# A change to a kernel

A Trainium2 kernel in raw Bass. Each change is traced through the code before it is run; then its result is given, and at the end why.

## The inputs

The reference program's inputs, by name, type and shape:

~~~text
dense_ctx: float32 [2048, 16]
ids: int32 [2048, 40]
tbl_0: float32 [125000, 64]
tbl_1: float32 [1000, 64]
tbl_2: float32 [12500, 64]
tbl_3: float32 [1000, 64]
tbl_4: float32 [125000, 64]
tbl_5: float32 [1250, 64]
tbl_6: float32 [125000, 64]
tbl_7: float32 [1250, 64]
tbl_8: float32 [1000, 64]
tbl_9: float32 [1000, 64]
tbl_10: float32 [1000, 64]
tbl_11: float32 [1000, 64]
tbl_12: float32 [1000, 64]
tbl_13: float32 [1000, 64]
tbl_14: float32 [1000, 64]
tbl_15: float32 [1250, 64]
tbl_16: float32 [1250, 64]
tbl_17: float32 [12500, 64]
tbl_18: float32 [1000, 64]
tbl_19: float32 [1000, 64]
tbl_20: float32 [1250, 64]
tbl_21: float32 [1000, 64]
tbl_22: float32 [1000, 64]
tbl_23: float32 [1250, 64]
tbl_24: float32 [12500, 64]
tbl_25: float32 [12500, 64]
tbl_26: float32 [12500, 64]
tbl_27: float32 [1250, 64]
tbl_28: float32 [1000, 64]
tbl_29: float32 [1000, 64]
tbl_30: float32 [12500, 64]
tbl_31: float32 [1250, 64]
tbl_32: float32 [12500, 64]
tbl_33: float32 [1250, 64]
tbl_34: float32 [1250, 64]
tbl_35: float32 [1250, 64]
tbl_36: float32 [1250, 64]
tbl_37: float32 [1250, 64]
tbl_38: float32 [1250, 64]
tbl_39: float32 [1250, 64]
W_top1: float32 [796, 512]
b_top1: float32 [512]
W_top2: float32 [512, 256]
b_top2: float32 [256]
W_top3: float32 [256, 1]
L0_rec_W: float32 [780, 64, 64]
~~~

## The kernel

This version passes the check below. Parts that the changes do not touch are left out, as marked.

~~~python
import concourse.bass as bass
from concourse import mybir
from contextlib import ExitStack
import itertools
BATCH, FIELDS, DIM = 2048, 40, 64
PAIRS = FIELDS * (FIELDS - 1) // 2
DENSE, H1, H2 = 16, 512, 256
P = 128
CB = 512
CHUNKS = BATCH // CB
SUB = CB // P
T = FIELDS // 2
FT = 4
FF = 2 * FT
KEPT = 6
MORE = range(2 * FT, 2 * KEPT)
FIRST_X = 30
XS = range(FIRST_X, FIRST_X + (T - 2 * FT) // 2)
KIND = (0, 0, 1, 1)
ROW_REST = 4
ROW_RING = 3
REDUCE_LAG = 3
VECTOR_RING = 3
VECTOR_EVERY = 5
VECTOR_SPACE = 10
POOL_RING = 2
POOL_EVERY = (4, 4, 4, 2)
LEVELS = (32, 16, 8, 4, 2, 1)
MADE = (2, 3)
MADE_FIELDS = range(2 * MADE[0], 2 * MADE[1] + 2)
CHOICES, CHOICE_ROWS = 8, 125
TABLE_PARTS = ((0, 112), (112, CHOICE_ROWS))
FIELD_ORDER = [0, 1, 2, 3, 8, 9, 10, 11, 4, 5, 6, 7] + list(range(12, FIELDS))
TILE = 32
TILES = P // TILE
SUMB = 2
PRING = 6
LAG = 4
UBUF = 3
GRING = 3
SLOT = 4
WRING = 7
PIECE_RING = 3
HUBS = (FT, KEPT)
SWAPS = (T, T + 1)
HUB_OF = dict(zip(SWAPS, HUBS))
ROLES = {FT: KEPT, FT + 1: KEPT + 1, KEPT: FT, KEPT + 1: FT + 1, SWAPS[0]: SWAPS[1]}
EARLY = 9
SINGLE = range(4, 10)
EARLY_EVERY = 2
ZTWO = 2
EMB_RING = 12
TSTEPS = T // 2
M1, M2 = H1 // P, H2 // P
TOP_GROUPS = M1 + M2 + 1
TOP_FIRST = 20
TOP_EVERY = 19
TURN_LAG = 8
HOLD = 2
TRANSPOSE_LEAD = 2
LANDING = (11, 17, 18, 18)
FIRST_PART = 44
FIRST_STEPS = 2
CHUNK_STEPS = {1: (115, 3.9), 2: (277, 4.9), 3: (477, 4.9)}
POOL_FROM = 275
def pair(i, j):
    return i * FIELDS - i * (i + 1) // 2 + (j - i - 1)
def pair_of(a, b):
    return pair(*sorted((FIELD_ORDER[a], FIELD_ORDER[b])))
def field(t, half):
    return 2 * HUB_OF[t] + 1 - half if t in HUB_OF else 2 * t + half
def make_columns(kind):
    hub, swap = HUBS[0], SWAPS[0]
    columns = []
    for t in range(hub + 1, T):
        new = [("col", k, t) for k in range(hub + 1, t) if kind == 0 or t < 2 * FT or k not in (KEPT, KEPT + 1)]
        if t % 4 == 3:
            first = len(columns) % 2
            s = t - 3
            own = s == hub
            halves = [("half", s, s + 1, s + 1 if own else hub, hub), ("half", s + 2, s + 3, swap, swap)]
            low = [(s + 2, s + 1), (s + 3, s + 3)] if own else [(s + 1, s), (s + 2, s + 1), (s + 3, s + 3)]
            high = [(s + 1, s + 2), (s + 2, s + 3)] if own else [(s, s), (s + 1, s + 2), (s + 2, s + 3)]
            hubs = [("hub",) + x + y + (hub,) for x, y in zip(low, high)]
            new = new[:first] + halves + hubs + new[first:]
        columns += new
    if kind:
        columns = [x[:1] + tuple(ROLES.get(t, t) for t in x[1:]) for x in columns]
    return columns
def banks_of(step):
    return step[1:3] if step[0] == "half" else (step[5], step[5]) if step[0] == "hub" else (step[2], step[2])
def moving(step, h, e):
    if step[0] == "half":
        return step[1 + h] if h != e else step[3 + h]
    return step[1 + 2 * h + e] if step[0] == "hub" else step[1]
def fields_of(step, h, e):
    return field(moving(step, h, e), h), field(banks_of(step)[h], e)
RUNS = {0: (((6, 0, 5), (4, 5, 6), (6, 6, 8)), ((7, 0, 6), (5, 6, 8))),
        1: (((4, 0, 4), (2, 4, 5), (0, 5, 6), (2, 6, 8)), ((5, 0, 4), (3, 4, 6), (1, 6, 8)))}
AGAINST = {0: range(FF), 1: [f % FT for f in range(FF)]}
for j, x in enumerate(XS):
    a, b = 2 * FT + 2 * j, 2 * FT + 2 * j + 1
    RUNS[x] = tuple(((2 * a + h, 0, len(MORE)), (2 * b + h, len(MORE), FF)) for h in (0, 1))
    AGAINST[x] = [*MORE, *MORE]
ROW_TILES = list(range(FT, T)) + [0, 1]
ALL_ROWS = ROW_TILES + list(XS)
def runs_of(t):
    return RUNS[t] if t in RUNS else tuple(((2 * t + h, 0, FF),) for h in (0, 1))
def row_pairs(t):
    out, seen = [], set()
    for runs in runs_of(t):
        for at, first, last in runs:
            for f in AGAINST.get(t, range(FF))[first:last]:
                new = f != at and (at, f) not in seen and (f, at) not in seen and (t not in RUNS or f < at or f == at + 1)
                seen.add((at, f))
                out.append((at, f) if new else None)
    return out
def tiles_used(step):
    if step[0] == "two":
        return tiles_used(step[1]) + tiles_used(step[2])
    if step[0] == "row":
        return sorted({at // 2 for runs in runs_of(step[1]) for at, _, _ in runs})
    tiles = {*banks_of(step), *(moving(step, h, e) for h in (0, 1) for e in (0, 1))}
    return sorted({HUB_OF.get(t, t) for t in tiles})
def make_row_steps(kind):
    tiles = [1, 0]
    for t in range(FT, T):
        tiles.append(t)
        if kind and t > 2 * FT and t % 2:
            tiles.append(XS[(t - 2 * FT) // 2])
    return [("row", t, s) for t in tiles for s in range(SUB)]
COLUMN_STEPS = [make_columns(kind) for kind in (0, 1)]
ROW_STEPS = [make_row_steps(kind) for kind in (0, 1)]
N_COLUMNS = [len(x) for x in COLUMN_STEPS]
PARTS = 2
def make_whole(kind):
    steps, rows = [], list(ROW_STEPS[kind])
    count = len(rows)
    every = (N_COLUMNS[kind] - ROW_REST) / count
    for m, step in enumerate(COLUMN_STEPS[kind]):
        while rows and m >= (count - len(rows)) * every:
            assert max(tiles_used(rows[0])) <= max(max(tiles_used(x)) for x in COLUMN_STEPS[kind][:m + 1])
            steps.append(rows.pop(0))
        steps.append(step)
    assert not rows
    return steps
# ... lines 147 to 160 left out
def spread(columns, rows):
    every = (len(columns) + 1) / (len(rows) + 1)
    out = []
    for m in range(len(columns) + 1):
        count = len(rows) if m == len(columns) else min(len(rows), int((m + 1) / every))
        out += rows[sum(x[0] == "row" for x in out):count]
        out += columns[m:m + 1]
    return out
FIRST = make_first()
N = len(FIRST)
STEPS = [FIRST] + [make_whole(kind) for kind in KIND[1:]]
assert all(len(x) == N for x in STEPS)
COLUMNS = [[n for n, s in enumerate(steps) if s[0] != "row"] for steps in STEPS]
ROWS = [[n for n, s in enumerate(steps) if s[0] == "row"] for steps in STEPS]
COLUMN_COUNT = [N_COLUMNS[kind] for kind in KIND]
assert [len(x) for x in COLUMNS] == COLUMN_COUNT
COLUMNS_BEFORE = [sum(COLUMN_COUNT[:c]) for c in range(CHUNKS)]
GROUPS = 2
LAST_GROUP = GROUPS - 1
ROW_BLOCK = 2 * GROUPS
ROW_BLOCKS = -(-len(ALL_ROWS) * 2 * FF // P)
ZG = ROW_BLOCK + ROW_BLOCKS
H2_BLOCK = 2
DENSE_AT = len(ROW_TILES) * 2 * FF
def parts(c):
    return range(PARTS) if c == 0 else range(1)
def samples(c, q):
    width = CB // len(parts(c))
    return slice(q * width, (q + 1) * width)
def blocks_of(c, q):
    count = SUB // len(parts(c))
    return range(q * count, (q + 1) * count)
def part_of(c, n):
    return n * len(parts(c)) // N
def stream(c, q):
    return q if c == 0 else PARTS - 1 + c
STREAMS = stream(CHUNKS - 1, 0) + 1
assert all(count % SLOT == 0 for count in N_COLUMNS)
STREAM_KINDS = [KIND[c] for c in range(CHUNKS) for _ in parts(c)]
SLOTS = [(kind, x) for kind in STREAM_KINDS for x in range(N_COLUMNS[kind] // SLOT)]
FIRST_SLOT = [sum(N_COLUMNS[kind] // SLOT for kind in STREAM_KINDS[:x]) for x in range(STREAMS)]
def given_slot(x):
    kind, at = SLOTS[x]
    return kind * N_COLUMNS[0] // SLOT + at
def column_of(c, n):
    return len(parts(c)) * COLUMNS[c].index(n) % COLUMN_COUNT[c]
def slot_of(c, n):
    return FIRST_SLOT[stream(c, part_of(c, n))] + column_of(c, n) // SLOT
def make_pieces():
    out = []
    for c in range(CHUNKS):
        for n in ROWS[c]:
            x = stream(c, part_of(c, n)), STEPS[c][n][1]
            if x not in out:
                out.append(x)
    return out
PIECES = make_pieces()
PIECE = {x: i for i, x in enumerate(PIECES)}
def piece_of(c, n):
    return PIECE[stream(c, part_of(c, n)), STEPS[c][n][1]]
SLOT_DONE = {slot_of(c, n): c * N + n for c in range(CHUNKS) for n in COLUMNS[c]}
PIECE_DONE = {piece_of(c, n): c * N + n for c in range(CHUNKS) for n in ROWS[c]}
def make_loads():
    out = [(SLOT_DONE.get(x - WRING, -1), 2 * x / WRING, "slot", x) for x in range(len(SLOTS))]
    out += [(PIECE_DONE.get(x - PIECE_RING, -1), 2 * x / PIECE_RING - 1, "piece", x) for x in range(len(PIECES))]
    return [x[2:] for x in sorted(out)]
LOADS = make_loads()
Z_FIRST = (0, P // 2)
assert Z_FIRST[1] % (SUMB * PARTS) == 0
def group_at(m):
    return max(g for g in range(GROUPS) if Z_FIRST[g] <= m)
def make_places(kind):
    out, count = [], [0] * GROUPS
    for m in range(N_COLUMNS[kind]):
        g = group_at(m)
        sums = []
        for halves in (((0, 0), (0, 1)), ((1, 0), (1, 1))):
            k = count[g]
            count[g] += 1
            sums += [(h, e, e, k % TILES, k // TILES) for h, e in halves]
        out.append(sums)
    assert max(count) <= P
    return out
PLACES = [make_places(kind) for kind in (0, 1)]
Z_LAST = {}
for kind in (0, 1):
    for m, sums in enumerate(PLACES[kind]):
        for h, e, bank, cg, r in sums:
            Z_LAST[kind, group_at(m), bank, cg] = m, h, e
ROWS_SUMMED = max(TILE * cg + r + 1 for m, sums in enumerate(PLACES[1]) if group_at(m) for _, _, _, cg, r in sums)
FREE_ROWS = P - ROWS_SUMMED
assert 2 * FREE_ROWS >= DENSE
def rows_summed(c, g):
    return ROWS_SUMMED if KIND[c] and g == LAST_GROUP else P
def make_batches():
    out = []
    for c in range(CHUNKS):
        width = len(parts(c))
        batches = []
        for q in parts(c):
            for g in range(GROUPS):
                end = Z_FIRST[g + 1] if g < LAST_GROUP else COLUMN_COUNT[c]
                for m in range(Z_FIRST[g], end, SUMB * width):
                    batches.append((q, g, range(m, min(m + SUMB * width, end))))
        out.append(batches)
    return out
BATCHES = make_batches()
SUMS_BEFORE = [sum(len(BATCHES[x]) for x in range(c)) for c in range(CHUNKS)]
def last_product(c, j):
    q, _, columns = BATCHES[c][j]
    return (q * COLUMN_COUNT[c] + columns[-1]) // len(parts(c))
PRODUCT_SUMMED = {}
# ... lines 273 to 276 left out
Z_GROUPS = {}
for c in range(CHUNKS):
    for j, (q, g, _) in enumerate(BATCHES[c]):
        Z_GROUPS[c, g, q] = j
Z_ORDER = list(Z_GROUPS)
TOPS = [(1, m) for m in range(M1)] + [(2, m) for m in range(M2)] + [(3, 0)]
assert len(TOPS) == TOP_GROUPS
def make_needs():
    needs = {}
    for c in range(CHUNKS):
        for n, s in enumerate(STEPS[c]):
            for t in tiles_used(s):
                needs.setdefault((c, part_of(c, n), t // 2), n)
    return needs
NEEDS = make_needs()
def make_emb_last():
    out = {}
    for c in range(CHUNKS):
        for n, step in enumerate(STEPS[c]):
            for t in tiles_used(step):
                out[c, t // 2] = c * N + n
    return out
EMB_LAST = make_emb_last()
def emb_at(c, t):
    return (c * TSTEPS + t // 2) % EMB_RING * 2 + t % 2
def emb_before(c, i):
    x = c * TSTEPS + i - EMB_RING
    return EMB_LAST[divmod(x, TSTEPS)] if x >= 0 else None
def reduced_in(c, which):
    return sum(x < (c + 1) * N for x in which)
def issue_step(c, q, f, s):
    if c == 0 and q == 0:
        return 0
    f += blocks_of(c, q).index(s) / len(blocks_of(c, q))
    i, j = int(f // 4), f % 4
    here = NEEDS[c, q, i]
    before = NEEDS[c, q, i - 1] if i else here - 4
    in_time = c * N + before + j * (here - before) / 4 - 14
    begin, every = CHUNK_STEPS[c] if c else (FIRST_PART, FIRST_STEPS)
    steady = begin + every * f
    return max(1, int(min(in_time, steady)))
def tiles_at(c, t, q):
    return range(t, t + (1 if (c, q) == (0, 0) and t in SINGLE else 2))
def make_transposes():
    out = []
    for c in range(CHUNKS):
        for q in parts(c):
            new, t = [], 0
            while t < T:
                new.append((c, t, q))
                t += len(tiles_at(c, t, q))
            out += sorted(new, key=lambda x: x != (0, MADE[0], 0))
    return out
TRANSPOSES = make_transposes()
TURN_OF = {(c, x, q): n for n, (c, t, q) in enumerate(TRANSPOSES) for x in tiles_at(c, t, q)}
def turned(c, step, q):
    return max(TURN_OF[c, t, q] for t in tiles_used(step))
def make_transpose_steps():
    out = []
    for c, t, q in TRANSPOSES:
        i = t // 2
        need = c * N + min(n for n, s in enumerate(STEPS[c]) if part_of(c, n) == q and {*tiles_at(c, t, q)} & {*tiles_used(s)})
        if c == 0 and q == 0:
            at = max(need - TRANSPOSE_LEAD, 0)
        else:
            issued = issue_step(c, q, 4 * i + 3, blocks_of(c, q)[-1])
            at = min(need - TRANSPOSE_LEAD, issued + LANDING[c])
            if emb_before(c, i) is not None:
                at = max(at, emb_before(c, i) + 2)
# ... lines 346 to 348 left out
TRANSPOSE_STEPS = make_transpose_steps()
def make_top_steps():
    out = []
    for c in range(1, CHUNKS):
        at = [x for x, *_ in TRANSPOSE_STEPS if c * N + TOP_FIRST <= x < (c + 1) * N - TOP_EVERY][:TOP_GROUPS]
        while len(at) < TOP_GROUPS:
            at.append(at[-1] + TOP_EVERY)
        out += at
    return out
TOP_STEPS = make_top_steps()
def make_reducers():
    rows = [c * N + n for c in range(CHUNKS) for n in ROWS[c]]
    early = [x for x in rows if x < N // PARTS and max(tiles_used(FIRST[x])) <= EARLY]
    on_vector = set(early[EARLY_EVERY - 1::EARLY_EVERY])
    on_vector.update([x for x in rows if x < N and x not in early][VECTOR_EVERY - 1::VECTOR_EVERY])
    for at in TOP_STEPS:
        on_vector.update([x for x in rows if x < at and x // N == at // N][-VECTOR_RING:])
    on_pool = set()
    for c, every in enumerate(POOL_EVERY):
        others = [x for x in rows if x >= POOL_FROM and x // N == c and x not in on_vector]
        on_pool.update(others[every - 1::every])
    return [x for x in rows if x not in on_vector and x not in on_pool], sorted(on_vector), sorted(on_pool)
ON_SCALAR, ON_VECTOR, ON_POOL = make_reducers()
def make_gathers():
    order, rings, counts = [], {}, {}
    filled = {}
    for c in range(CHUNKS):
        for q in parts(c):
            for t in range(T):
                if (c, q) == (0, 0) and t in MADE:
                    continue
                place = ("first", t)
                if t >= KEPT:
                    rings[c, q, t] = len(rings)
                    place = ("ring", rings[c, q, t] % GRING)
                filled[place] = filled.get(place, 0) + 2 * len(blocks_of(c, q))
                counts[c, q, t] = filled[place]
                order.append((c, q, t))
    return order, rings, counts
GATHERS, RING_USE, GATHERED = make_gathers()
RING_ORDER = list(RING_USE)
def make_order():
    out = []
    transposes = list(TRANSPOSE_STEPS)
    sums = [(c, j) for c in range(CHUNKS) for j in range(len(BATCHES[c]))]
    reduces, turns = [], []
    def add_sum():
        at, j = sums.pop(0)
        out.append(("sum", at, j))
        q, g, _ = BATCHES[at][j]
        if Z_GROUPS[at, g, q] == j:
            out.append(("copy z", at, g, q))
    for c in range(CHUNKS):
        for n in range(N):
            while transposes and transposes[0][0] <= c * N + n:
                out.append(("transpose",) + transposes.pop(0)[1:])
                if out[-1][1:] == (0, 0, 0):
                    out.append(("back",))
            if c * N + n in TOP_STEPS:
                out.append(("top", c - 1, TOP_STEPS.index(c * N + n) % TOP_GROUPS))
            out.append(("pairs", c, n))
            if n in ROWS[c]:
                at = c * N + n
                visits = [x for x in TOP_STEPS if at < x <= at + VECTOR_SPACE and x // N == c]
                reduces.append((min(visits) - 1 if at in ON_VECTOR and visits else at + REDUCE_LAG, c, n))
                reduces.sort()
            while reduces and reduces[0][0] <= c * N + n:
                _, at, r = reduces.pop(0)
                out.append(("reduce", at, r))
                if c * N + n >= at * N + ROWS[at][-1] and not any(x[1] == at for x in reduces):
                    turns += [(c * N + n + (x + 1) * TURN_LAG, at, x) for x in (0, 1)]
            while turns and turns[0][0] <= c * N + n:
                out.append(("turn",) + turns.pop(0)[1:])
            while sums and sums[0][0] * N + COLUMNS[sums[0][0]][last_product(*sums[0])] + LAG <= c * N + n:
                add_sum()
    out += [("reduce", at, r) for _, at, r in reduces]
    while sums:
        add_sum()
    if reduces:
        turns += [(0, CHUNKS - 1, x) for x in (0, 1)]
    out += [("turn",) + turn[1:] for turn in turns]
    out += [("top", CHUNKS - 1, group) for group in range(TOP_GROUPS)]
    return out
def make_room(order):
    out, held, ahead = [], [], []
    for i, o in enumerate(order):
        if o[0] == "reduce" and o[1] * N + o[2] in ON_SCALAR:
            steps, j = 0, i + 1
            while j < len(order) and steps < HOLD and order[j][0] not in ("transpose", "top", "turn", "copy z"):
                steps += order[j][0] == "pairs"
                j += 1
            if held or j < len(order) and steps < HOLD and order[j][0] != "turn":
                held.append(o)
                continue
        if o[0] == "turn":
            out += held
            held = []
        out.append(o)
        if o[0] in ("transpose", "top", "copy z") and (i + 1 == len(order) or order[i + 1][0] != "top"):
            out += held
            held = []
    return out + held
ORDER = make_room(make_order())
def make_pool_order():
    out = [(issue_step(c, q, 2 * t + e, s), "gather", c, q, t, e, s)
           for c, q, t in GATHERS for e in (0, 1) for s in blocks_of(c, q)]
    for x in ON_POOL:
        place = max([i for i, o in enumerate(out) if o[0] <= x + 1], default=-1) + 1
        out.insert(place, (x + 1, "reduce", x))
    return [o[1:] for o in out]
POOL_ORDER = make_pool_order()
USES = [o for o in ORDER if o[0] in ("pairs", "transpose", "back", "turn", "top")]
BUFFER = {o: i % UBUF for i, o in enumerate(USES)}
BEFORE = {o: USES[i - UBUF] if i >= UBUF else None for i, o in enumerate(USES)}
Z_COPIES = [o[1:] if o[0] == "copy z" else (o[1], ROW_BLOCK + 2 * o[2], 0) for o in ORDER if o[0] in ("copy z", "turn")]
Z_COPY = {x: i + 1 for i, x in enumerate(Z_COPIES)}
def pair_tower(nc, ids, first_ids, tables, w_pairs, w_rows, dense, dense_rows, w1, b1, w2, b2, w3, y):
    f32 = mybir.dt.float32
    i32, u32 = mybir.dt.int32, mybir.dt.uint32
    ALU = mybir.AluOpType
    ACT = mybir.ActivationFunctionType
    ctx = ExitStack()
    with ctx:
        def sb(name, shape, dt=f32):
            return ctx.enter_context(nc.sbuf_tensor(name, shape, dt))
        def sem(name):
            return ctx.enter_context(nc.semaphore(name))
        weights = sb("weights", [P, WRING, SLOT, P])
        row_weights = sb("row_weights", [P, PIECE_RING, FF * DIM])
        index = sb("index", [P, CHUNKS * SUB * FIELDS], i32)
        first_fields = sb("first_fields", [P, 2, SUB, FF * DIM])
        more_fields = sb("more_fields", [P, 2, SUB, len(MORE) * DIM])
        gathered = sb("gathered", [P, GRING, SUB, P])
        emb = sb("emb", [P, 2 * EMB_RING, CB])
        emb_swap = sb("emb_swap", [P, 2, CB])
        prod = sb("prod", [P, PRING, 2, CB])
        row_prod = sb("row_prod", [P, ROW_RING, 2, FF * DIM])
        row_prod_p = sb("row_prod_p", [P, POOL_RING, 2, FF * DIM])
        row_prod_v = sb("row_prod_v", [P, VECTOR_RING, 2, FF * DIM])
        row_sums = sb("row_sums", [P, 2, SUB, ROW_BLOCKS * P])
        z = sb("z", [P, ZG + ZTWO, CB])
        h1 = sb("h1", [P, M1, CB])
        h2 = z[:, H2_BLOCK:H2_BLOCK + M2, :]
        ysb = h1[:, 0, 0:P]
        w12s = sb("w12s", [P, 2, ZG, P])
        w3s = sb("w3s", [P, M2, TILE])
        b1s = sb("b1s", [P, M1])
        b2s = sb("b2s", [P, M2])
        ident = sb("ident", [P, P])
        numbers = sb("numbers", [P, CHOICES], i32)
        number_floats = sb("number_floats", [P, CHOICES])
        made_tables = h1
        made_ids = z[:, 4:6, :].bitcast(i32)
        id_floats = z[:, 6:8, :]
        band = sb("band", [P, 2 * TILE - 1])
        ones = sb("ones", [1, P])
        u = ctx.enter_context(nc.psum_tensor("u", [P, UBUF, 2, CB], f32))
        zacc = ctx.enter_context(nc.psum_tensor("zacc", [P, 2, CB], f32))
        index_loaded = sem("index_loaded")
        rest_loaded = sem("rest_loaded")
        small_loaded = sem("small_loaded")
        w12_loaded = [sem(f"w12_loaded{i}") for i in (0, 1)]
        dense_loaded = [sem(f"dense_loaded{c}") for c in range(CHUNKS)]
        ids_loaded = sem("ids_loaded")
        tables_loaded = [sem(f"tables_loaded{i}") for i in (0, 1)]
        numbers_made = sem("numbers_made")
        floats_made = sem("floats_made")
        ids_spread = sem("ids_spread")
        choices_made = sem("choices_made")
        choices_read = sem("choices_read")
        rows_back = sem("rows_back")
        fields_made = sem("fields_made")
        ident_made = sem("ident_made")
        band_made = sem("band_made")
# ... lines 523 to 530 left out
        rows_reduced_v = sem("rows_reduced_v")
        rows_reduced_p = sem("rows_reduced_p")
        halved = sem("halved")
        rows_turned = sem("rows_turned")
        u_ready = sem("u_ready")
        prod_ready = sem("prod_ready")
        sums_done = sem("sums_done")
        z_copied = sem("z_copied")
        top_ready = sem("top_ready")
        top_copied = sem("top_copied")
        out_stored = sem("out_stored")
        block = ctx.enter_context(nc.Block())
        def z_blocks(c, q, count=1):
            first = q + (ZG * (c % 2) if q < ZTWO else 0)
            return z[:, first:first + count, :]
        def load_table(engine, i):
            rows = tables[MADE_FIELDS[i]].rearrange("(p k) d -> p (k d)", p=CHOICE_ROWS)
            for first, last in TABLE_PARTS:
                engine.dma_start(made_tables[first:last, i, :], rows[first:last, :]).then_inc(tables_loaded[i // 2], 16)
        def kept(c, s, t):
            fields, at = (first_fields, t) if t < FT else (more_fields, t - FT)
            return fields[:, c % 2, s, at * P:(at + 1) * P]
        @block.sync
        def _(sp):
            first = len(blocks_of(0, 0)) * FIELDS
            sp.dma_start(index[:, 0:first], ids[:, 0:first]).then_inc(index_loaded, 16)
            for i in (0, 1):
                load_table(sp, i)
            for i, (kind, x) in enumerate(LOADS):
                if i == WRING + PIECE_RING:
                    sp.dma_start(index[:, first:], ids[:, first:]).then_inc(rest_loaded, 16)
                if kind == "slot":
                    if x >= WRING:
                        sp.wait_ge(u_ready, SLOT_DONE[x - WRING] + 1)
                    sp.dma_start(weights[:, x % WRING, :, :], w_pairs[given_slot(x), :, :, :]).then_inc(w_loaded[x % WRING], 16)
                else:
                    if x >= PIECE_RING:
                        sp.wait_ge(u_ready, PIECE_DONE[x - PIECE_RING] + 1)
                    sp.dma_start(row_weights[:, x % PIECE_RING, :], w_rows[ALL_ROWS.index(PIECES[x][1]), :, :]
                                 ).then_inc(piece_loaded[x % PIECE_RING], 16)
        @block.gpsimd
        def _(pool):
            pool.memset(ident[:, :], 0.0).then_inc(ident_made, 1)
            pool.wait_ge(ident_made, 1)
            pool.affine_select(out=ident[:, :], in_=ident[:, :], compare_op=ALU.not_equal, fill=1.0, base=0,
                               pattern=[[-1, P]], channel_multiplier=1).then_inc(ident_made, 1)
            pool.iota(numbers[:, :], pattern=[[1, CHOICES]], base=0, channel_multiplier=CHOICES).then_inc(numbers_made, 1)
            pool.wait_ge(index_loaded, 16)
            def gather(c, q, t, e, s):
                first = e == 0 and s == blocks_of(c, q)[0]
                if first and (c, q, t) == (0, 1, 0):
                    pool.wait_ge(rest_loaded, 16)
                if first and t < KEPT:
                    if c >= 2 and t == 0:
                        pool.wait_ge(prod_ready, (c - 2) * N + ROWS[c - 2][-1] + 1)
                    if c >= 2:
                        pool.wait_ge(rows_transposed, TURN_OF[c - 2, t, len(parts(c - 2)) - 1] + 1)
                elif first and RING_USE[c, q, t] >= GRING:
                    at, part, tile = RING_ORDER[RING_USE[c, q, t] - GRING]
                    pool.wait_ge(rows_transposed, TURN_OF[at, tile, part] + 1)
                if issue_step(c, q, 2 * t + e, s):
                    pool.wait_ge(prod_ready, issue_step(c, q, 2 * t + e, s))
                col = (c * SUB + s) * FIELDS + 2 * t + e
                if t < KEPT:
                    to = kept(c, s, t)[:, e * DIM:(e + 1) * DIM]
                    done = first_gathered[t]
                else:
                    to = gathered[:, RING_USE[c, q, t] % GRING, s, e * DIM:(e + 1) * DIM]
                    done = rows_gathered[RING_USE[c, q, t] % GRING]
                pool.indirect_dma_start(
                    out=to, out_offset=None, in_=tables[2 * t + e],
                    in_offset=bass.IndirectOffsetOnAxis(ap=index[:, col:col + 1].bitcast(u32), axis=0),
                ).then_inc(done, 16)
            def reduce_row(at):
                c, n = divmod(at, N)
                r = ON_POOL.index(at)
                pool.wait_ge(prod_ready, at + 1)
                if c >= 2 and at == min(x for x in ON_POOL if x >= c * N):
                    pool.wait_ge(rows_turned, 2 * (c - 1))
                _, t, s = STEPS[c][n]
                q = 2 * ALL_ROWS.index(t) * FF
                x = row_prod_p[:, r % POOL_RING, :, :].rearrange("p h (f d) -> p (h f) d", d=DIM)
                for i, width in enumerate(LEVELS):
                    if i:
                        pool.wait_ge(halved, r * (len(LEVELS) - 1) + i)
                    last = i == len(LEVELS) - 1
                    to = row_sums[:, c % 2, s, q:q + 2 * FF].unsqueeze(2) if last else x[:, :, 0:width]
                    nc.gpsimd.tensor_tensor(to, x[:, :, 0:width], x[:, :, width:2 * width], ALU.add
                                            ).then_inc(rows_reduced_p if last else halved, 1)
            for o in POOL_ORDER:
                if o[0] == "gather":
                    gather(*o[1:])
                else:
                    reduce_row(o[1])
        @block.scalar
        def _(act):
            act.dma_start(made_ids[0:1, :, :], first_ids).then_inc(ids_loaded, 16)
            for i in (2, 3):
                load_table(act, i)
            act.dma_start(w3s[:, :, :], w3).then_inc(small_loaded, 16)
            act.dma_start(b1s[:, :], b1).then_inc(small_loaded, 16)
            act.dma_start(b2s[:, :], b2).then_inc(small_loaded, 16)
            def load_w12(x):
                c, group = divmod(x, TOP_GROUPS - 1)
                if group < M1:
                    act.dma_start(w12s[:, x % 2, :, :], w1[KIND[c], group, :, :, :]).then_inc(w12_loaded[x % 2], 16)
                else:
                    act.dma_start(w12s[:, x % 2, 0:M1, :], w2[group - M1, :, :, :]).then_inc(w12_loaded[x % 2], 16)
            def load_dense(c):
                if not KIND[c]:
                    act.dma_start(row_sums[:, c % 2, :, DENSE_AT:DENSE_AT + DENSE], dense[:, c * SUB:(c + 1) * SUB, :]
                                  ).then_inc(dense_loaded[c], 16)
            load_dense(0)
            load_dense(1)
            def copy_emb(c, t, q, o):
                act.wait_ge(rows_transposed, TURN_OF[c, t, q] + 1)
                i = t // 2
                if emb_before(c, i) is not None:
                    act.wait_ge(prod_ready, emb_before(c, i) + 1)
                at = samples(c, q)
                hub = HUBS[KIND[c]]
                if hub in tiles_at(c, t, q):
                    if c >= 2:
                        act.wait_ge(prod_ready, (c - 1) * N)
                    for h in (0, 1):
                        to, of = slice((1 - h) * DIM, (2 - h) * DIM), slice(h * DIM, (h + 1) * DIM)
                        nc.scalar.activation(emb_swap[to, c % 2, at], u[of, BUFFER[o], hub - t, at], ACT.Copy)
                first, count = emb_at(c, t), len(tiles_at(c, t, q))
                nc.scalar.activation(emb[:, first:first + count, at], u[:, BUFFER[o], 0:count, at], ACT.Copy
                                     ).then_inc(emb_ready, 1)
            def copy_back(o):
                act.wait_ge(rows_back, 1)
                at = blocks_of(0, 0)
                nc.scalar.activation(first_fields[:, 0, at.start:at.stop, MADE[0] * P:(MADE[1] + 1) * P],
                                     u[:, BUFFER[o], 0:len(at), 0:len(MADE) * P], ACT.Copy).then_inc(fields_made, 1)
            def copy_z(c, g, q):
                act.wait_ge(sums_done, SUMS_BEFORE[c] + Z_GROUPS[c, g, q] + 1)
                free_z(c, 2 * g)
                at = samples(c, q)
                rows = rows_summed(c, g)
                nc.scalar.activation(z_blocks(c, 2 * g, 2)[0:rows, :, at], zacc[0:rows, :, at], ACT.Copy).then_inc(z_copied, 1)
            def free_z(c, q):
                if c and q >= ZTWO:
                    act.wait_ge(top_ready, (c - 1) * TOP_GROUPS +
                                (TOP_GROUPS if H2_BLOCK <= q < H2_BLOCK + M2 else M1))
            def copy_turned(c, x, o):
                act.wait_ge(rows_turned, 2 * c + x + 1)
                first = ROW_BLOCK + 2 * x
                free_z(c, first)
                if x == 1 and not KIND[c]:
                    for h in (0, 1):
                        ins = nc.scalar.activation(z[h * DIM:(h + 1) * DIM, first, :], u[0:DIM, BUFFER[o], 0, :], ACT.Copy)
                else:
                    ins = nc.scalar.activation(z[:, first:first + 2 - x, :], u[:, BUFFER[o], 0:2 - x, :], ACT.Copy)
                ins.then_inc(z_copied, 1)
                if x == 1 and c + 2 < CHUNKS:
                    load_dense(c + 2)
            def reduce_rows(c, n):
                act.wait_ge(prod_ready, c * N + n + 1)
                r = ON_SCALAR.index(c * N + n)
                if c >= 2 and c * N + n == min(x for x in ON_SCALAR if x >= c * N):
                    act.wait_ge(rows_turned, 2 * (c - 1))
                _, t, s = STEPS[c][n]
                slot = r % ROW_RING
                for h in (0, 1):
                    for f in range(FF):
                        q = (2 * ALL_ROWS.index(t) + h) * FF + f
                        x = row_prod[:, slot, h, f * DIM:(f + 1) * DIM]
                        last = nc.scalar.activation(x, x, ACT.Copy, accum_out=row_sums[:, c % 2, s, q:q + 1])
                last.then_inc(rows_reduced, 1)
            def copy_top(c, group, o):
# ... lines 702 to 708 left out
                if layer < 3:
                    to, bias = (h1, b1s) if layer == 1 else (h2, b2s)
                    to = to[:, m, :]
                    if layer == 1 and not KIND[c]:
                        to = to.rearrange("p (h s) -> p h s", h=2)
                        acc = u[:, BUFFER[o], :, 0:CB // 2]
                    nc.scalar.activation(to, acc, ACT.Relu, bias=bias[:, m:m + 1]).then_inc(top_copied, 1)
                    next_load = c * (TOP_GROUPS - 1) + group + 2
                    if next_load < CHUNKS * (TOP_GROUPS - 1):
# ... lines 718 to 725 left out
            for o in ORDER:
# ... lines 727 to 733 left out
                elif o[0] == "copy z":
                    copy_z(o[1], o[2], o[3])
                elif o[0] == "reduce" and o[1] * N + o[2] in ON_SCALAR:
                    reduce_rows(o[1], o[2])
                elif o[0] == "turn":
# ... lines 739 to 743 left out
        def _(dve):
            dve.memset(band[:, :], 0.0).then_inc(band_made, 1)
            dve.wait_ge(band_made, 1)
            dve.memset(band[:, TILE - 1:TILE], 1.0).then_inc(band_made, 1)
            dve.memset(row_sums[:, :, :, DENSE_AT + DENSE:(ROW_BLOCKS - 1) * P + DIM], 0.0).then_inc(sums_cleared, 1)
            dve.memset(ones[:, :], 1.0).then_inc(floats_made, 1)
            dve.wait_ge(numbers_made, 1)
# ... lines 751 to 760 left out
            def multiply(c, n, o):
# ... lines 762 to 765 left out
                if step[0] == "row":
# ... lines 767 to 770 left out
                    else:
                        x = first_fields[:, c % 2, s:s + 1, :].broadcast_to([P, 2, FF * DIM])
                    if c * N + n in ON_VECTOR:
                        r = ON_VECTOR.index(c * N + n)
                        result = row_prod_v[:, r % VECTOR_RING, :, :]
                        if r >= VECTOR_RING:
                            dve.wait_ge(rows_reduced_v, r - VECTOR_RING + 1)
                    elif c * N + n in ON_POOL:
                        r = ON_POOL.index(c * N + n)
                        result = row_prod_p[:, r % POOL_RING, :, :]
                        if r >= POOL_RING:
                            dve.wait_ge(rows_reduced_p, r - POOL_RING + 1)
                    else:
                        r = ON_SCALAR.index(c * N + n)
                        result = row_prod[:, r % ROW_RING, :, :]
                        if r >= ROW_RING:
                            dve.wait_ge(rows_reduced, r - ROW_RING + 1)
                    if n == min(x for x in ROWS[c] if part_of(c, x) == q):
                        for t in range(FT):
                            if (c, q, t) in GATHERED:
                                dve.wait_ge(first_gathered[t], GATHERED[c, q, t] * 16)
                            else:
                                dve.wait_ge(fields_made, 1)
                    if t in XS and n == min(x for x in ROWS[c] if STEPS[c][x][1] in XS):
                        for tile in range(FT, KEPT):
                            dve.wait_ge(first_gathered[tile], GATHERED[c, q, tile] * 16)
                    if len(x.shape) == len(products.shape) and x.shape[1] == 4:
                        result = result.rearrange("p h (i s) -> p (h i) s", i=2)
                    nc.vector.tensor_tensor(result, products, x, ALU.mult).then_inc(prod_ready, 1)
                    return
                m = COLUMNS[c].index(n)
# ... lines 802 to 805 left out
                if step[0] == "two":
                    width = CB // PARTS
                    at = samples(c, q)
                    t, last = (emb_at(c, banks_of(x)[0]) for x in step[1:3])
                    if step[1][0] == "half":
                        x = emb[:, t:t + 4, at].rearrange("p (i h) s -> p h i s", h=2)
                        products = products.rearrange("p h (i s) -> p h i s", s=width)
                        result = result.rearrange("p h (i s) -> p h i s", s=width)
                    elif t == last:
                        x = emb[:, t:t + 1, at].broadcast_to([P, 4, width])
                        products = products.rearrange("p h (i s) -> p (h i) s", s=width)
                        result = result.rearrange("p h (i s) -> p (h i) s", s=width)
                    else:
                        x = emb[:, t:last + 1:last - t, at].unsqueeze(1).broadcast_to([P, 2, 2, width])
                        products = products.rearrange("p h (i s) -> p h i s", s=width)
                        result = result.rearrange("p h (i s) -> p h i s", s=width)
                else:
                    t = emb_at(c, banks_of(step)[0])
                    if step[0] == "half":
                        x = emb[:, t:t + 2, :]
                    else:
                        x = emb[:, t:t + 1, :].broadcast_to([P, 2, CB])
                nc.vector.tensor_tensor(result, products, x, ALU.mult).then_inc(prod_ready, 1)
            def reduce_row(c, n):
                dve.wait_ge(prod_ready, c * N + n + 1)
                if c >= 2 and c * N + n == min(x for x in ON_VECTOR if x >= c * N):
                    dve.wait_ge(rows_turned, 2 * (c - 1))
                _, t, s = STEPS[c][n]
                q = 2 * ALL_ROWS.index(t) * FF
                x = row_prod_v[:, ON_VECTOR.index(c * N + n) % VECTOR_RING, :, :].rearrange("p h (f d) -> p (h f) d", d=DIM)
                nc.vector.tensor_reduce(row_sums[:, c % 2, s, q:q + 2 * FF], x,
                                        mybir.AxisListType.X, ALU.add).then_inc(rows_reduced_v, 1)
            for o in ORDER:
                if o[0] == "pairs":
                    multiply(o[1], o[2], o)
                elif o[0] == "reduce" and o[1] * N + o[2] in ON_VECTOR:
                    reduce_row(o[1], o[2])
        @block.tensor
        def _(pe):
            def buffer_free(o):
# ... lines 846 to 848 left out
                if last[0] == "pairs":
                    pe.wait_ge(prod_ready, last[1] * N + last[2] + 1)
                elif last[0] == "transpose":
                    pe.wait_ge(emb_ready, TURN_OF[last[1:]] + 1)
# ... lines 853 to 858 left out
            def transpose_step(c, first, q, b):
                for h, t in enumerate(tiles_at(c, first, q)):
                    if t < KEPT:
                        pe.wait_ge(first_gathered[t], GATHERED[c, q, t] * 16)
                    else:
                        ring = RING_USE[c, q, t] % GRING
                        pe.wait_ge(rows_gathered[ring], GATHERED[c, q, t] * 16)
                    for s in blocks_of(c, q):
                        x = kept(c, s, t) if t < KEPT else gathered[:, ring, s, :]
                        last = nc.tensor.transpose(u[:, b, h, s * P:(s + 1) * P], x, ident[:, :])
                last.then_inc(rows_transposed, 1)
            def make_step(b):
# ... lines 871 to 874 left out
                for i in (0, 1):
                    pe.wait_ge(tables_loaded[i], 2 * len(TABLE_PARTS) * 16)
                width = CB // PARTS
                for k in range(CHOICES):
                    pe.wait_ge(choices_made, k + 1)
                    for i in range(len(MADE_FIELDS)):
                        h, e = divmod(i, 2)
                        last = nc.tensor.matmul(u[e * DIM:(e + 1) * DIM, b, h, 0:width],
                                                made_tables[0:CHOICE_ROWS, i, k * DIM:(k + 1) * DIM],
                                                prod[0:CHOICE_ROWS, k % PRING, h, e * width:(e + 1) * width],
                                                start=(k == 0), stop=(k == CHOICES - 1))
                    if k < CHOICES - 1:
                        last.then_inc(choices_read, 1)
                last.then_inc(rows_transposed, 1)
            def back_step(b):
                pe.wait_ge(emb_ready, TURN_OF[0, MADE[0], 0] + 1)
                for s, (h, t) in itertools.product(blocks_of(0, 0), enumerate(MADE)):
                    last = nc.tensor.transpose(u[:, b, s, h * P:(h + 1) * P], emb[:, emb_at(0, t), s * P:(s + 1) * P],
                                               ident[:, :])
                last.then_inc(rows_back, 1)
            seen = set()
            def pair_step(c, n, b):
                step = STEPS[c][n]
                q = part_of(c, n)
                if step[0] == "row":
                    x = piece_of(c, n)
                    if ("piece", x) not in seen:
                        seen.add(("piece", x))
                        pe.wait_ge(piece_loaded[x % PIECE_RING], (x // PIECE_RING + 1) * 16)
                else:
                    x = slot_of(c, n)
                    if ("slot", x) not in seen:
                        seen.add(("slot", x))
                        pe.wait_ge(w_loaded[x % WRING], (x // WRING + 1) * 16)
                last = turned(c, step, q)
                if ("turned", last) not in seen:
                    seen.add(("turned", last))
                    pe.wait_ge(emb_ready, last + 1)
                if step[0] == "row":
# ... lines 914 to 923 left out
                columns = step[1:3] if step[0] == "two" else [step]
                for i, part in enumerate(columns):
                    unit = (column_of(c, n) + i) % SLOT
                    to = samples(c, i) if step[0] == "two" else slice(0, CB)
                    for h, g in itertools.product((0, 1), range(TILES)):
                        half = slice(h * DIM, (h + 1) * DIM)
                        of = slice(g * TILE, (g + 1) * TILE)
                        t = moving(part, h, g * TILE // DIM)
                        y = emb_swap[half, c % 2, samples(c, q)] if t in HUB_OF else emb[half, emb_at(c, t), samples(c, q)]
                        last = nc.tensor.matmul(u[of, b, h, to], weights[half, x % WRING, unit, of], y, start=True, stop=True)
                last.then_inc(u_ready, 1)
            def sum_step(c, j):
                q, g, columns = BATCHES[c][j]
                pe.wait_ge(prod_ready, c * N + COLUMNS[c][last_product(c, j)] + 1)
                before = Z_ORDER.index((c, g, q)) - 1
                if before >= 0 and (j == 0 or BATCHES[c][j - 1][:2] != (q, g)):
# ... lines 940 to 949 left out
            def turn_rows(c, x, b):
                pe.wait_ge(rows_reduced, reduced_in(c, ON_SCALAR))
                pe.wait_ge(rows_reduced_v, reduced_in(c, ON_VECTOR))
                if reduced_in(c, ON_POOL):
                    pe.wait_ge(rows_reduced_p, reduced_in(c, ON_POOL))
                if x == 1 and not KIND[c]:
                    pe.wait_ge(dense_loaded[c], 16)
                for g in range(2 - x):
                    first = (2 * x + g) * P
                    rows = P if x == 0 or KIND[c] else DIM
                    for s in range(SUB):
                        last = nc.tensor.transpose(u[0:rows, b, g, s * P:(s + 1) * P],
                                                   row_sums[:, c % 2, s, first:first + rows], ident[:, :])
                last.then_inc(rows_turned, 1)
            def top_group(c, group, b):
                layer, m = TOPS[group]
# ... lines 966 to 1018 left out
def z_rows(kind):
    out = []
    for m, s in enumerate(COLUMN_STEPS[kind]):
        for h, e, bank, cg, r in PLACES[kind][m]:
            row = (2 * group_at(m) + bank) * P + TILE * cg + r
            out.append((row, pair_of(*fields_of(s, h, e))))
    for r, t in enumerate(ALL_ROWS if kind else ROW_TILES):
        out += [(ROW_BLOCK * P + r * 2 * FF + i, pair_of(*x)) for i, x in enumerate(row_pairs(t)) if x]
    assert sorted(p for _, p in out) == list(range(PAIRS))
    return out
def dense_row(kind, i):
    return 2 * LAST_GROUP * P + i // FREE_ROWS * P + ROWS_SUMMED + i % FREE_ROWS if kind else ROW_BLOCK * P + DENSE_AT + i
def kernel(**inputs):
# ... lines 1032 to 1036 left out
    def given(name, a):
        a = np.ascontiguousarray(a)
        arrays[name] = a
        return nc.dram_tensor(name, a.shape, mybir.dt.from_np(a.dtype), kind="ExternalInput").ap()
# ... lines 1041 to 1047 left out
    def matrix(at, other):
        x = w[pair_of(at, other)]
        return x if FIELD_ORDER[at] < FIELD_ORDER[other] else x.T
    columns = COLUMN_STEPS[0] + COLUMN_STEPS[1]
    w_pairs = np.zeros((2, DIM, len(columns), P), w.dtype)
    for m, step in enumerate(columns):
        for h, e in itertools.product((0, 1), (0, 1)):
            w_pairs[h, :, m, e * DIM:(e + 1) * DIM] = matrix(*fields_of(step, h, e))
    w_pairs = given("w_pairs", w_pairs.reshape(P, len(columns) // SLOT, SLOT, P).transpose(1, 0, 2, 3))
    w_rows = np.zeros((len(ALL_ROWS), 2, DIM, FF, DIM), w.dtype)
    for r, t in enumerate(ALL_ROWS):
        for i, x in enumerate(row_pairs(t)):
            if x:
                w_rows[r, i // FF, :, i % FF, :] = matrix(*x)
    w_rows = given("w_rows", w_rows.reshape(len(ALL_ROWS), P, FF * DIM))
    top1 = np.asarray(inputs["W_top1"])
    w1 = np.zeros((2, ZG * P, H1), top1.dtype)
# ... lines 1065 to 1083 left out
    y = nc.dram_tensor("y", (BATCH, 1), mybir.dt.float32, kind="ExternalOutput").ap()
# ... lines 1085 to 1088 left out
~~~

## The check

Each version is built for the chip and then run in the instruction-level simulator with its race detector on. The run must end, and the outputs must be finite and agree with the reference within bounds. A version can fail by a data race, a semaphore race, a deadlock, NaN or inf, wrong values, a read of memory that it has not written, or a refusal by the build. The simulator fills memory that was never written with NaN and refuses most reads of bytes that still belong to an earlier tile.

## Change 1, to the kernel above

~~~diff
--- before.py
+++ after.py
@@ -26,6 +26,7 @@
 POOL_RING = 2
 POOL_EVERY = (4, 4, 4, 2)
 LEVELS = (32, 16, 8, 4, 2, 1)
+LEVEL_SPACE = 3
 MADE = (2, 3)
 MADE_FIELDS = range(2 * MADE[0], 2 * MADE[1] + 2)
 CHOICES, CHOICE_ROWS = 8, 125
@@ -454,7 +455,11 @@
            for c, q, t in GATHERS for e in (0, 1) for s in blocks_of(c, q)]
     for x in ON_POOL:
         place = max([i for i, o in enumerate(out) if o[0] <= x + 1], default=-1) + 1
-        out.insert(place, (x + 1, "reduce", x))
+        for i in range(len(LEVELS)):
+            out.insert(place, (x + 1, "reduce", x, i))
+            place += 1
+            if place < len(out) and out[place][0] <= x + LEVEL_SPACE:
+                place += 1
     return [o[1:] for o in out]
 POOL_ORDER = make_pool_order()
 USES = [o for o in ORDER if o[0] in ("pairs", "transpose", "back", "turn", "top")]
@@ -601,27 +606,28 @@
                     out=to, out_offset=None, in_=tables[2 * t + e],
                     in_offset=bass.IndirectOffsetOnAxis(ap=index[:, col:col + 1].bitcast(u32), axis=0),
                 ).then_inc(done, 16)
-            def reduce_row(at):
+            def reduce_row(at, i):
                 c, n = divmod(at, N)
                 r = ON_POOL.index(at)
-                pool.wait_ge(prod_ready, at + 1)
-                if c >= 2 and at == min(x for x in ON_POOL if x >= c * N):
-                    pool.wait_ge(rows_turned, 2 * (c - 1))
+                if i == 0:
+                    pool.wait_ge(prod_ready, at + 1)
+                    if c >= 2 and at == min(x for x in ON_POOL if x >= c * N):
+                        pool.wait_ge(rows_turned, 2 * (c - 1))
+                else:
+                    pool.wait_ge(halved, r * (len(LEVELS) - 1) + i)
                 _, t, s = STEPS[c][n]
                 q = 2 * ALL_ROWS.index(t) * FF
                 x = row_prod_p[:, r % POOL_RING, :, :].rearrange("p h (f d) -> p (h f) d", d=DIM)
-                for i, width in enumerate(LEVELS):
-                    if i:
-                        pool.wait_ge(halved, r * (len(LEVELS) - 1) + i)
-                    last = i == len(LEVELS) - 1
-                    to = row_sums[:, c % 2, s, q:q + 2 * FF].unsqueeze(2) if last else x[:, :, 0:width]
-                    nc.gpsimd.tensor_tensor(to, x[:, :, 0:width], x[:, :, width:2 * width], ALU.add
-                                            ).then_inc(rows_reduced_p if last else halved, 1)
+                width = LEVELS[i]
+                last = i == len(LEVELS) - 1
+                to = row_sums[:, c % 2, s, q:q + 2 * FF].unsqueeze(2) if last else x[:, :, 0:width]
+                nc.gpsimd.tensor_tensor(to, x[:, :, 0:width], x[:, :, width:2 * width], ALU.add
+                                        ).then_inc(rows_reduced_p if last else halved, 1)
             for o in POOL_ORDER:
                 if o[0] == "gather":
                     gather(*o[1:])
                 else:
-                    reduce_row(o[1])
+                    reduce_row(o[1], o[2])
         @block.scalar
         def _(act):
             act.dma_start(made_ids[0:1, :, :], first_ids).then_inc(ids_loaded, 16)
~~~

### Trace

1. The hunks in order.
 - Hunk 1 adds the constant `LEVEL_SPACE = 3`.
 - Hunk 2 makes `make_pool_order` insert six entries per pool row, one per level, and step over at most one following entry with step at most `x + LEVEL_SPACE` after each.
 - Hunk 3 gives `reduce_row` a level `i`. The `prod_ready` and `rows_turned` waits run at `i == 0`, the `halved` wait otherwise. `row_prod_p`, `row_sums`, `halved` and `rows_reduced_p` are touched as before.
 - Hunk 3 also passes `o[2]`.
 - No shape, size or engine changes.

2. Tuple shapes. A row entry is `(x + 1, "reduce", x, i)`; after `o[1:]` it is `("reduce", x, i)`, so `reduce_row(o[1], o[2])` receives the row and the level. A gather entry keeps `("gather", c, q, t, e, s)`. The scan reads only `o[0]`, present in both.

3. Can two rows' levels interleave, so that `halved` counts mix? For the next row x' > x, `place` follows the last entry with `o[0] <= x' + 1`. All six levels of x carry x + 1, so they precede it. `ON_POOL` is sorted. Row r therefore increments `halved` from 5r to 5r+5 on one queue, and level i waits for 5r+i: for r=0, 1 to 5; for r=1, 6 to 10. Every increment comes from a level that is itself ordered by the preceding wait. The counts stay exact.

4. Does a level read stale bytes? The Trainium skill's GPSIMD page says consecutive Pool instructions are no barrier between cores. Level i has `pool.wait_ge(halved, r * (len(LEVELS) - 1) + i)`, met only when level i-1 has completed. Level 0 has `prod_ready >= at + 1`. Gathers placed between write `gathered`, `first_fields` or `more_fields`, never `row_prod_p` or `row_sums`. Reuse of the product slot is held by the vector's `dve.wait_ge(rows_reduced_p, r - POOL_RING + 1)`, and the last level alone increments that. The `rows_turned` wait at level 0 precedes the last level's `row_sums` write.

5. Gather order among gathers is unchanged, since insertion never swaps entries; `GATHERED` counts and ring waits keep their meaning.

6. The serious question is a cycle. A gather of step x+2 or x+3 now stands before the row's remaining levels. It waits for `prod_ready`, and a ring tile's first gather also waits for the transpose of the ring tile three earlier. Does either need row r's reduction? Product r+2 needs it through `POOL_RING = 2`, as does the turn.

7. Sizes. Kind 1 has 100 columns and 96 rows; kind 0 has 124 and 72; N = 196. For kind 1 `every` is 1.0, so rows fall at even n from 0 to 190. Chunk 3 starts at 588. Its gathers are all at the steady step int(477 + 4.9 f), up to 671.

8. Transposes of chunk 3, the smaller of `need - 2` and issued + 18: pair 4 at 591, pair 5 at 607, pair 6 at 630, pair 7 at 650, pair 8 at 670, pair 9 at 689. The `emb_before` bounds lie in chunk 2 (below 588) and do not raise these. The final lines of `make_transpose_steps` are left out, so the steps rest on the printed part.

9. Blocking first gathers are those of odd tiles: tile 11 at 584 waits for 591, tile 13 at 604 for 607, tile 15 at 624 for 630, tile 17 at 643 for 650, tile 19 at 663 for 670. Even tiles wait for transposes already a few steps past.

10. Pool rows of chunk 3. `TOP_STEPS` are 630, 650, 670, 689, 708, 727, 746; the three rows before each go to the vector engine. Taking every second remaining row gives 590, 594, ..., 622, 632, 636, 640, 650, 654, 658, 662, 672, 676 and on. Typical spacing is 4, so r+2 can be only 8 steps off, and a seven-step block is worth testing case by case.

11. Cases.
 - Row 602: gather 604 lies between its levels (604 <= 605) and needs the transpose at 607; r+2 is 610. The transpose comes first.
 - Row 622: gather 624 needs 630; r+1 is 632 and r+2 is 636, because 624 to 628 went to vector. Product 632 needs only row 618, already reduced.
 - Row 640: gather 643 needs 650, which `make_order` emits before pairs 650; r+1 is 650 and needs row 636; r+2 is 654. Clear by four.
 - Gather 663 is not within a row's levels: 658 reaches 661, and for 662 it already stands in front. Then r+2 is 676 against 670.

12. Chunk 2 rows: every fourth remaining row, the last being 576, so gather 584 falls in no row's levels. Rows are at least 8 apart, r+2 at least 16, more than any block of about seven. The same margin holds for chunk 1's rows from 275, where gather 384 would wait for 391.

13. Could a turn on the tensor queue precede the needed transpose? Chunk 1's last row is 386, reduced in order at 389, first turn at 397, after 391. Chunk 2's last row is 582, first turn 593, after 591, and its pool rows have ended by 576 anyway. Chunk 3's turns come long after its last gather at 671. The `prod_ready` part of a gather needs products only through x+2, below any r+2.

14. Conversely, do gathers wait too long for a transpose? Pair 7 at 650 needs tile 15's last gather at 632; the pool is released at 630, and the rows before it need products at most near 632. No cycle arises.

15. `buffer_free`, `multiply` and `turn_rows` are partly left out; the printed waits suffice here. A risky new access is the gather of step 643 between levels of row 640, closed by product 654, not 650, being the one that waits on row 640. Data ordering is closed by the `halved` waits. The forecast is a pass.

Verdict before the run: it passes the check (chance of passing: 92 in 100).

### Result

The version passed the check. It also gave the right result on a Trainium2 chip.

## Why change 1 passed

A near version deadlocked:

~~~text
DeadlockException: Deadlock detected!
simulate(): machine quiescent with 6 timeline(s) still parked — deadlock:
  Core 0: DVE waits for PL, PL waits for DVE.
  Core 0: DVE is stuck at I-9714 (TensorTensor, kernel.py:805): rows_reduced_p (Sem145) is 27 and must be >= 28. PL I-3191 (TensorTensor, kernel.py:624) would add 1, but comes 2 instructions after I-3188, where PL is stuck; 35 more instructions would add to it.
  Core 0: PL is stuck at I-3188 (RegisterMove, just before kernel.py:605): prod_ready (Sem149) is 602 and must be >= 603. DVE I-9714 (TensorTensor, kernel.py:805) would add 1, but DVE is stuck at it; 181 more instructions would add to it.
[cut]
~~~

From that version to this one:

~~~diff
--- before.py
+++ after.py
@@ -27,5 +27,5 @@
 POOL_EVERY = (4, 4, 4, 2)
 LEVELS = (32, 16, 8, 4, 2, 1)
-LEVEL_SPACE = 10
+LEVEL_SPACE = 3
 MADE = (2, 3)
 MADE_FIELDS = range(2 * MADE[0], 2 * MADE[1] + 2)
~~~

The weak place is a gather set between two levels of a pool row: it must not wait for a product that itself waits for that row. `if place < len(out) and out[place][0] <= x + LEVEL_SPACE` keeps this right. With 3, such a gather waits for `prod_ready` at most x + 3, that is, products through x + 2. `dve.wait_ge(rows_reduced_p, r - POOL_RING + 1)` makes only row r + 2 need row r, and pool rows of chunk 3 lie at least 4 apart, so that product is at least x + 8. First gathers that also wait for a transpose get it before r + 2 too.

The near version had 10. Its vector engine stood at `rows_reduced_p` 27, needing 28, so r = 29, which matches product 602; row 27 is 594. The pool stood at a gather needing `prod_ready` 603. Recounted, row 590's six levels run past gather 597, so row 594's start after it and step over 598, 599, 600, 601 and 603 (603 <= 604). Gather 603 thus precedes the last level of 594, product 602 waits for that level, and the gather waits for product 602. The rule comes from the code; the message confirms the cycle.

The trace in hindsight. Step 6 asked the deciding question, and steps 10, 11 and 13 answered it: r + 2 can be 8 steps off, while the gather "needs products only through x+2". Step 9's list, "Blocking first gathers are those of odd tiles: tile 11 at 584", omits tile 9 of chunk 3: its gather is at 565 and the transpose of tile 6 at 572. The neighbouring pool rows are 560 and 568; 565 exceeds 563 and precedes row 568, so it falls inside neither, and step 12's margin holds. Steps 8 and 15 rested partly on left-out lines of `make_transpose_steps`, `buffer_free` and `multiply`. Step 15 is wrong to count `turn_rows` among the partly left-out functions: it is printed whole, up to `last.then_inc(rows_turned, 1)`. The result settles the doubt about a cycle, in the simulator and on the chip.

To carry over. When waiting work is moved between the parts of a ring slot's reduction, compare the latest product that work waits for with the first product that needs the slot back, counting how far earlier insertions have pushed the later ones.
